# A change to a kernel

A Trainium2 kernel in Tile for eight cores. Each change is traced through the code before it is run; then its result is given, and at the end why.

## The inputs

From the reference program:

~~~python
kernel_name = 'mk_macaron_d1_jaxref_r8_d39879'
~~~

The reference program's inputs, by name, type and shape, before any split over the cores:

~~~text
L0_attn_x: bfloat16 [16, 256, 128]
L0_attn_Wq: bfloat16 [128, 128]
L0_attn_bq: bfloat16 [128]
L0_attn_Wk: bfloat16 [128, 128]
L0_attn_bk: bfloat16 [128]
L0_attn_Wv: bfloat16 [128, 128]
L0_attn_bv: bfloat16 [128]
L0_attn_Wo: bfloat16 [128, 128]
L0_attn_bo: bfloat16 [128]
L0_ffn_wqkv: bfloat16 [2, 128, 1536]
L0_ffn_q_scale: bfloat16 [2, 64]
L0_ffn_k_scale: bfloat16 [2, 64]
L0_ffn_wo: bfloat16 [2, 512, 128]
L0_ffn_ln_g: bfloat16 [2, 128]
L0_ffn_ln_b: bfloat16 [2, 128]
L0_ffn_w1: bfloat16 [2, 128, 682]
L0_ffn_b1: bfloat16 [2, 682]
L0_ffn_w2: bfloat16 [2, 341, 128]
L0_ffn_b2: bfloat16 [2, 128]
~~~

## The kernel

This version passes the check below. Parts that the changes do not touch are left out, as marked.

~~~python
import numpy as np
import ml_dtypes
import concourse.bass as bass
import concourse.tile as tile
from concourse import mybir
F32 = mybir.dt.float32
BF = mybir.dt.bfloat16
A = mybir.ActivationFunctionType
O = mybir.AluOpType
NCORE = 8
T = 256
HC = (114, 114, 113)
HO = (0, 114, 228)
HID = 341
def input_shard_spec():
    return {"L0_attn_x": (("core_a", "core_b", "hbm"), None, None)}
def _consts():
    bf = ml_dtypes.bfloat16
    p = np.arange(128)
    ident = np.eye(128, dtype=np.float32)
    cmat = ident - 1.0 / 128
    ones = np.full((128, 128), 1.0 / 128, np.float32)
    sel = (p[:, None] // 32 == p[None, :] // 32).astype(np.float32)
    i32 = (p[:, None] % 32 == np.arange(32)[None, :]).astype(np.float32)
    mk = np.zeros((128, 8, 128), np.float32)
    for s in range(8):
# ... lines 27 to 34 stand in the diff
    c1 = np.concatenate([sel, i32, mk.reshape(128, -1)], 1).astype(bf)
    half = np.arange(0, 64, 2, dtype=np.float64)
    inv = 1.0 / 10000.0 ** (half / 64)
    t = np.arange(T, dtype=np.float64)
    fr = inv[:, None] * t[None, :]
    base = (half + 0.4 * 64) / (1.4 * 64)
    sc = base[:, None] ** ((t[None, :] - T // 2) / 32.0)
    tabs = []
# ... lines 43 to 49 stand in the diff
class View:
    def __init__(self, vt, chain=()):
        self.vt, self.chain = vt, chain
    def _add(self, *step):
        return View(self.vt, self.chain + (step,))
    def __getitem__(self, i):
        return self._add("get", i)
    def rearrange(self, p, **kw):
        return self._add("rearrange", p, kw)
    def unsqueeze(self, d):
        return self._add("unsqueeze", d)
    def to_broadcast(self, sh):
        return self._add("to_broadcast", sh)
    def real(self):
        a = self.vt.tile
        for s in self.chain:
            if s[0] == "get":
                a = a[s[1]]
            elif s[0] == "rearrange":
                a = a.rearrange(s[1], **s[2])
            else:
                a = getattr(a, s[0])(s[1])
        return a
class VT(View):
    def __init__(self, tile_=None, psum=None, avail=0.0):
        self.vt, self.chain = self, ()
        self.tile, self.psum, self.avail = tile_, psum, avail
        self.writers, self.readers = [], []
        self.users = 0
        self.bank = None
def _real(a):
    return a.real() if isinstance(a, View) else a
class Op:
    def __init__(self, alts, reads, writes, tset, stream):
        self.alts, self.reads, self.writes, self.tset, self.stream = alts, reads, writes, tset, stream
# ... lines 85 to 91 left out
class Recorder:
    def __init__(self, nc, psum_pool):
        self.nc, self.pool = nc, psum_pool
        self.ops, self.stream = [], 0
    def psum(self, dt=F32):
        return VT(psum=dt)
    def emit(self, alts, out, ins, tset=None, after=()):
        outs_ = {o.vt for o in out}
        ins_ = {i.vt for i in ins if isinstance(i, View)}
        op = Op(alts, ins_, outs_, tset, self.stream)
        for p in after:
            op.preds[p] = True
        for t in ins_:
            for w in t.writers:
                if w is not op:
                    op.preds[w] = True
        for t in outs_:
            if t.readers or t in ins_:
                for p in t.readers + t.writers:
                    if p is not op:
                        op.preds[p] = True
                t.writers, t.readers = [], []
            elif t.psum is not None and t.writers:
                op.preds[t.writers[-1]] = True
        for t in ins_:
            t.readers.append(op)
        for t in outs_:
            t.writers.append(op)
        for t in ins_ | outs_:
            t.users += 1
        self.ops.append(op)
        return op
    def schedule(self, offset, seed=0, noise=0.0):
        rng = np.random.default_rng(seed)
        ops = self.ops
        pos = {o: i for i, o in enumerate(ops)}
        for o in ops:
            for p in o.preds:
                p.succs.append(o)
        for o in reversed(ops):
            best = 0.0
            for s in o.succs:
                best = max(best, s.prio + lat(o.alts[0][0], s.alts[0][0]))
            o.prio = best + min(a[1] for a in o.alts)
        for o in ops:
            o.prio += noise * rng.standard_normal()
        left = {o: len(o.preds) for o in ops}
# ... lines 139 to 145 stand in the diff
            cands = []
            nfree = sum(b is not None for b in banks)
            bank_t = sorted(b for b in banks if b is not None)
            for o in ready:
                need = sum(1 for t in o.writes if t.psum is not None and t.bank is None)
                if need > nfree:
                    continue
                base = max([0.0] + [t.avail for t in o.reads])
                if need:
                    base = max(base, bank_t[need - 1])
                opts = []
                for a in o.alts:
                    e = a[0]
                    rt = base
                    for p in o.preds:
                        rt = max(rt, fin[p][1] + lat(fin[p][0], e))
                    sw = 1283.0 if (e == "ACT" and o.tset and o.tset != cur) else 0.0
                    st = max(rt, eng[e] + sw)
                    opts.append((st + a[1], max(rt, eng[e]), st, a))
                f, key, st, a = min(opts, key=lambda z: z[0])
                cands.append((key, st, f, o, a))
            assert cands, "PSUM deadlock"
            k0 = min(c[0] for c in cands)
            e0 = min(cands, key=lambda c: (c[0], -(c[3].prio - offset * c[3].stream)))[4][0]
            cc = [c for c in cands if c[4][0] == e0 and c[0] <= k0 + 30]
            key, st, f, o, a = max(cc, key=lambda c: (c[3].prio - offset * c[3].stream, -pos[c[3]]))
            need = [t for t in o.writes if t.psum is not None and t.bank is None]
            for t in need:
                i = min((i for i in range(8) if banks[i] is not None), key=lambda i: banks[i])
# ... lines 175 to 177 left out
            if e == "ACT" and o.tset:
                cur = o.tset
            eng[e] = f if e != "SP" else st + 60
            fin[o] = (e, f)
            order.append((st, f, o, a))
            for t in o.reads | o.writes:
                t.users -= 1
                if t.psum is not None and t.users == 0:
                    banks[t.bank] = f + 160
            ready.remove(o)
            for s in o.succs:
                left[s] -= 1
                if not left[s]:
                    ready.append(s)
# ... lines 192 to 198 stand in the diff
                    t.tile = self.pool.tile([128, 512], t.psum, name=f"bk{t.bank}", tag=f"bk{t.bank}")
            if a[0] == "ACT" and o.tset and o.tset != cur:
                cur = o.tset
                self.nc.scalar.preload_act_table_set(cur)
            a[2]()
EXP = "natural_log_exp_and_others"
GELU = "gelu_and_others"
PECOL = 0.6
AFT = 2
def kernel(tc, ins, outs):
    nc = tc.nc
    V, S, G, PE = nc.vector, nc.scalar, nc.gpsimd, nc.tensor
    X = {k.replace("L0_", ""): v[tuple(slice(None) for _ in v.shape)] for k, v in ins.items()}
    out = outs[0]
    c0, c1, tab, km = _consts()
    d_c0 = nc.inline_tensor(c0, name="c_c0")
    d_c1 = nc.inline_tensor(c1, name="c_c1")
    d_tab = nc.inline_tensor(tab, name="c_tab")
    d_km = nc.inline_tensor(km, name="c_km")
    import contextlib
    with contextlib.ExitStack() as st:
        cp = st.enter_context(tc.sbuf_pool(name="const", bufs=1))
# ... lines 221 to 223 left out
        R = Recorder(nc, pB)
        named = {}
        def sb(shape, dt, name, avail=0.0):
            if name not in named:
                named[name] = VT(cp.tile(shape, dt, name=name), avail=avail)
                named[name].nm = name
            return named[name]
        xin = sb([128, 2, 2, 128], BF, "xin", 2600)
        C0 = sb([128, 384], BF, "c0", 3100)
        C1 = sb([128, 160], BF, "c1", 4400)
        mk = sb([128, 8, 128], BF, "mk", 7600)
        scr = sb([4, 64], BF, "scr", 4800)
# ... lines 236 to 242 stand in the diff
        w2 = [sb([128, 3, 128], BF, f"w2{l}", 9600 + 5000 * l) for l in range(2)]
        aw = sb([128, 4, 128], BF, "aw", 15500)
        kmt = sb([128, 4], F32, "kmt", 15500)
        def ld(o, i, e=nc.sync):
            e.dma_start(out=_real(o), in_=i)
        ld(xin.rearrange("p b n c -> p b (n c)"), X["attn_x"].rearrange("b (p n) c -> p b (n c)", n=2))
        ld(C0[:], d_c0[:, :], nc.scalar)
        for i, n in enumerate("qk"):
# ... lines 251 to 257 stand in the diff
        ld(b1r[:], X["ffn_b1"].unsqueeze(0), nc.gpsimd)
        ld(rows[4:5, :], X["attn_bq"].unsqueeze(0), nc.gpsimd)
        ld(rows[5:6, :], X["attn_bo"].unsqueeze(0), nc.gpsimd)
        ld(rows[6:7, :], X["attn_bv"].unsqueeze(0), nc.gpsimd)
        ld(mk[:], d_c1[:, 160:].rearrange("p (s k) -> p s k", s=8))
        for l in range(2):
            if l:
                ld(wq0[l][:], X["ffn_wqkv"][l, :, 0:1024])
                ld(wv0[l][:], X["ffn_wqkv"][l, :, 1024:1536])
            ld(wo[l][:], X["ffn_wo"][l].rearrange("(c p) d -> p c d", p=128))
            ld(w1r[l][:], X["ffn_w1"][l])
            for c in range(3):
                ld(w2[l][0 : HC[c], c, :], X["ffn_w2"][l, HO[c] : HO[c] + HC[c], :])
            ld(w2[l][113:114, 2, :], X["ffn_b2"][l : l + 1, :])
        for i, n in enumerate(("Wq", "Wk", "Wv", "Wo")):
            ld(aw[:, i, :], X["attn_" + n])
# ... lines 274 to 341 stand in the diff
            alts = []
            if act_n:
                alts.append(("ACT", 0.833 * act_n + 51, lambda: S.activation(_real(o), _real(i), A.Copy)))
            if dve:
                alts.append(("DVE", dve, lambda: V.tensor_copy(_real(o), _real(i))))
            if pool:
                alts.append(("POOL", pool, lambda: G.tensor_copy(_real(o), _real(i))))
# ... lines 349 to 356 stand in the diff
                for c in calls:
# ... lines 358 to 364 stand in the diff
                    dve=130,
                    pool=330,
                )
# ... lines 368 to 668 stand in the diff
~~~

## The check

Each version is built for the chip and then run in the instruction-level simulator with its race detector on. The run must end, and the outputs must be finite and agree with the reference within bounds. A version can fail by a data race, a semaphore race, a deadlock, NaN or inf, wrong values, a read of memory that it has not written, or a refusal by the build. The simulator fills memory that was never written with NaN and refuses most reads of bytes that still belong to an earlier tile. Tile gives a tile its slot at its first write; tiles of one tag take their slots in the order in which the code first writes them, while other ready work may be reordered; a deadlock over slots is found when the kernel is built.

## Change 1, to the kernel above

~~~diff
--- before.py
+++ after.py
@@ -27,8 +27,6 @@
         q = 32 * s + p % 32
         k0 = 0 if s < 4 else (64 if s < 6 else 128)
         key = k0 + np.arange(128)
-        if k0 == 64:
-            key = np.roll(key, 64)
         ok = (key[None, :] <= q[:, None]) & (q[:, None] <= key[None, :] + 64)
         mk[:, s, :] = np.where(ok, 0.0, -1e30)
     c0 = np.concatenate([ident, cmat, ones], 1).astype(bf)
@@ -43,7 +41,7 @@
     for s in (sc * 8.0, 1.0 / sc):
         for tr in (np.cos(fr), np.sin(fr)):
             tabs.append(np.tile(tr * s, (4, 1)))
-    tab = np.stack(tabs, 1).astype(bf)
+    tab = np.stack(tabs, 1).reshape(128, 4, 2, 128).transpose(0, 2, 1, 3).astype(bf)
     km = np.zeros((128, 4), np.float32)
     km[p, (p // 8) % 4] = 1.0
     return c0, c1, tab, km
@@ -139,7 +137,7 @@
         fin = {}
         eng = {"PE": 0.0, "ACT": 0.0, "DVE": 0.0, "POOL": 0.0, "SP": 0.0}
         banks = [0.0] * 8
-        cur = None
+        cur = EXP
         ready = [o for o in ops if not left[o]]
         order = []
         while ready:
@@ -192,7 +190,7 @@
         assert len(order) == len(ops)
         return order
     def issue(self, order):
-        cur = None
+        cur = EXP
         for st, f, o, a in order:
             for t in o.writes:
                 if t.psum is not None and t.tile is None:
@@ -236,7 +234,7 @@
         rows = sb([7, 128], BF, "rows", 8500)
         wq0 = [sb([128, 1024], BF, f"wqkr{l}", 4100 + 7000 * l) for l in range(2)]
         wv0 = [sb([128, 512], BF, f"wv{l}", 6000 + 6000 * l) for l in range(2)]
-        tabc = sb([128, 4, T], BF, "tabc", 5000)
+        tabc = sb([128, 2, 4, 128], BF, "tabc", 5000)
         b1r = sb([1, 2, 682], BF, "b1r", 9500)
         wo = [sb([128, 4, 128], BF, f"wo{l}", 8300 + 5000 * l) for l in range(2)]
         w1r = [sb([128, 682], BF, f"w1r{l}", 9000 + 5000 * l) for l in range(2)]
@@ -251,7 +249,7 @@
             ld(scr[2 * i : 2 * i + 2, :], X[f"ffn_{n}_scale"], nc.gpsimd)
         ld(wq0[0][:], X["ffn_wqkv"][0, :, 0:1024])
         ld(C1[:], d_c1[:, 0:160], nc.scalar)
-        ld(tabc[:], d_tab[:, :, :])
+        ld(tabc[:], d_tab[:, :, :, :])
         ld(wv0[0][:], X["ffn_wqkv"][0, :, 1024:1536])
         ld(rows[0:2, :], X["ffn_ln_g"], nc.gpsimd)
         ld(rows[2:4, :], X["ffn_ln_b"], nc.gpsimd)
@@ -274,68 +272,65 @@
         ld(kmt[:], d_km[:, :])
         ident, cmat, ones = C0[:, 0:128], C0[:, 128:256], C0[:, 256:384]
         sel, i32 = C1[:, 0:128], C1[:, 128:160]
-        one1 = sb([1, 1], BF, "one1")
-        V.memset(one1.real(), 1.0)
+        CH = [(b, h) for h in range(2) for b in range(2)]
         epsT = sb([128, 1], F32, "eps")
         V.memset(epsT.real(), 1e-5)
-        vaug, hsT, av = [], [], []
+        one2 = sb([33, 128], BF, "one2")
+        V.memset(one2.real(), 1.0)
+        b1b = [sb([33, 682], BF, f"b1b{l}") for l in range(2)]
+        for l in range(2):
+            V.memset(b1b[l].real(), 0.0)
+        vaug = [[sb([128, 8, 65], BF, f"v{b}{n}") for n in range(3)] for b in range(2)]
+        av = [[sb([128, 16, 9], BF, f"av{b}{n}") for n in range(2)] for b in range(2)]
         for b in range(2):
-            vs = [sb([128, 8, 65], BF, f"v{b}{n}") for n in range(3)]
             for n in range(3):
-                V.memset(vs[n][:, :, 64:65].real(), 1.0)
-            vaug.append(vs)
-            hh = [sb([128, T + 1], BF, f"hs{b}{n}") for n in range(2)]
-            hsT.append(hh)
-            V.memset(hh[0][64:128, 0:1].real(), 0.0)
-            V.memset(hh[0][0:64, T : T + 1].real(), 0.0)
-            for u in range(2):
-                o_ = sb([128, 2, T + 2], BF, f"oT{b}{u}")
-                V.memset(o_[:, :, 0:1].real(), 0.0)
-                V.memset(o_[:, :, T + 1 : T + 2].real(), 0.0)
-            for c in range(3):
-                g_ = sb([128, T + 2], BF, f"ga{b}{c}")
-                if c == 2:
-                    V.memset(g_[:, 1 : T + 1].real(), 1.0)
-                V.memset(g_[:, 0:1].real(), 0.0)
-                V.memset(g_[:, T + 1 : T + 2].real(), 0.0)
-            aa = [sb([128, 16, 9], BF, f"av{b}{n}") for n in range(2)]
+                G.memset(vaug[b][n][:, :, 64:65].real(), 1.0)
             for n in range(2):
-                V.memset(aa[n][:, :, 8:9].real(), 1.0)
-            av.append(aa)
+                G.memset(av[b][n][:, :, 8:9].real(), 1.0)
+        hsT, oTs, gas, xs, xbs, kq, rls = {}, {}, {}, {}, {}, {}, {}
+        for b, h in CH:
+            k = f"{b}{h}"
+            hsT[b, h] = [sb([128, 129], BF, f"hs{k}{n}") for n in range(2)]
+            if h == 0:
+                V.memset(hsT[b, h][0][64:128, 0:1].real(), 0.0)
+            V.memset(hsT[b, h][0][0:64, 128:129].real(), 0.0)
+            oTs[b, h] = sb([128, 4, 130], BF, f"oT{k}")
+            gas[b, h] = sb([128, 3, 130], BF, f"ga{k}")
+            V.memset(gas[b, h][:, 2, :].real(), 1.0)
+            for t_ in (oTs[b, h], gas[b, h]):
+                if h == 0:
+                    V.memset(t_[:, :, 0:1].real(), 0.0)
+                V.memset(t_[:, :, 129:130].real(), 0.0)
+            xs[b, h] = sb([128, 128], F32, f"x{k}")
+            xbs[b, h] = sb([128, 128], BF, f"xb{k}")
+            kq[b, h] = [sb([128, 2, 2, 128 + 64 * h], BF, f"qk{k}{u}") for u in range(2)]
+            rls[b, h] = sb([128, 48], F32, f"rl{k}")
         cols = sb([128, 7], F32, "cols")
         colb = sb([128, 7], BF, "colb")
         csc = sb([128, 2, 4], F32, "csc")
         screp = sb([4, 2, 4, 32], BF, "screp")
         w1 = [sb([128, 682], BF, f"w1{l}") for l in range(2)]
-        b1 = [sb([128, 6], F32, f"b1{l}") for l in range(2)]
         wqk = [[sb([128, 2, 128], BF, f"wqk{l}{u}") for u in range(4)] for l in range(2)]
-        tabs = {(l, i): sb([128, 2, 2, T], BF, f"tab{l}{i}") for l in range(2) for i in range(2)}
+        tabs = {(l, h): sb([128, 2, 2, 2, 128], BF, f"tab{l}{h}") for l in range(2) for h in range(2)}
         bop = sb([128, 1], F32, "bop")
-        rl = [sb([128, 96], F32, f"rl{b}") for b in range(2)]
         def d1(n):
             return 1.042 * n + 65
         def d2(n):
             return 0.521 * n + 65
-        def d4(n):
-            return 0.26 * n + 65
-        def act(o, i, f, n, tset=None, alts=(), **kw):
+        def act(o, i, f, n, tset=None, **kw):
             ns = 0.833 * n + 51 + (93 if any(isinstance(v, View) for v in kw.values()) else 0)
             def fn():
                 S.activation(_real(o), _real(i), f, **{k: _real(v) for k, v in kw.items()})
-            R.emit([("ACT", ns, fn)] + list(alts), [o], [i] + list(kw.values()), tset)
-        def tt(o, a, b, op, ns, pool=None, first=None, sq=None):
+            R.emit([("ACT", ns, fn)], [o], [i] + list(kw.values()), tset)
+        def tt(o, a, b, op, ns, pool=None, sq=None):
             alts = [("DVE", ns, lambda: V.tensor_tensor(_real(o), _real(a), _real(b), op=op))]
             if pool:
-                p = ("POOL", pool, lambda: G.tensor_tensor(_real(o), _real(a), _real(b), op=op))
-                alts = [p] if first == "POOL" else alts + [p]
+                alts.append(("POOL", pool, lambda: G.tensor_tensor(_real(o), _real(a), _real(b), op=op)))
             if sq:
                 alts.append(("ACT", sq, lambda: S.activation(_real(o), _real(a), A.Square)))
             return R.emit(alts, [o], [a, b])
-        def ts(o, a, s1, s2, ns, pool=None, **kw):
-            alts = [("DVE", ns, lambda: V.tensor_scalar(_real(o), _real(a), _real(s1), _real(s2), **kw))]
-            if pool:
-                alts.append(("POOL", pool, lambda: G.tensor_scalar(_real(o), _real(a), _real(s1), _real(s2), **kw)))
-            R.emit(alts, [o], [a, s1, s2])
+        def ts(o, a, s1, s2, ns, **kw):
+            R.emit([("DVE", ns, lambda: V.tensor_scalar(_real(o), _real(a), _real(s1), _real(s2), **kw))], [o], [a, s1, s2])
         def stt(o, a, s, b, ns, **kw):
             R.emit([("DVE", ns, lambda: V.scalar_tensor_tensor(_real(o), _real(a), _real(s), _real(b), **kw))], [o], [a, s, b])
         def copy(o, i, act_n=None, dve=None, pool=None):
@@ -349,8 +344,9 @@
             R.emit(alts, [o], [i])
         def mm(o, l, r, n, start=True, stop=True, **kw):
             return (o, [l, r], n, lambda: PE.matmul(_real(o), _real(l), _real(r), start=start, stop=stop, **kw))
-        def tr(o, i, n):
-            return (o, [i, ident], n, lambda: PE.transpose(_real(o), _real(i), ident.real()))
+        def tr(o, i, n, k=None):
+            id_ = ident if k is None else ident[0:k, 0:k]
+            return (o, [i, ident], n, lambda: PE.transpose(_real(o), _real(i), id_.real()))
         def pe(calls, conc=1, after=()):
             ns = sum(max(c[2], 32) for c in calls) * PECOL / conc
             def fn():
@@ -358,7 +354,7 @@
                     c[3]()
             return R.emit([("PE", ns, fn)], [c[0] for c in calls], [v for c in calls for v in c[1]], after=after)
         def setup_wqk(l):
-            for u in range(4):
+            for u in (0, 2, 1, 3):
                 copy(
                     wqk[l][u].rearrange("p j (h d) -> p j h d", h=4),
                     wq0[l][:, 256 * u : 256 * u + 256].rearrange("p (h j d) -> p j h d", h=4, j=2),
@@ -368,301 +364,322 @@
         def setup_scales():
             copy(screp[:].rearrange("p j r d -> p r j d"), scr[:].rearrange("p (j d) -> p j d", j=2).unsqueeze(1).to_broadcast([4, 4, 2, 32]), dve=130)
             pt = R.psum(BF)
-            pe([tr4(pt[:, 4 * j : 4 * j + 4], screp[:, j].rearrange("p r d -> p (r d)"), 4, 4) for j in range(2)])
+            pe([tr(pt[:, 4 * j : 4 * j + 4], screp[:, j].rearrange("p r d -> p (r d)"), 4, 4) for j in range(2)])
             copy(csc[:].rearrange("p j i -> p (j i)"), pt[:, 0:8], dve=75)
-        def tr4(o, i, k, n):
-            return (o, [i, ident], n, lambda: PE.transpose(_real(o), _real(i), ident[0:k, 0:k].real()))
         def setup_cols():
             pt = R.psum(BF)
-            pe([tr4(pt[:, 0:7], rows[:, :], 7, 7)])
+            pe([tr(pt[:, 0:7], rows[:, :], 7, 7)])
             copy(cols[:], pt[:, 0:7], dve=75)
             copy(colb[:], pt[:, 0:7], dve=75)
-        def setup_tab(l):
+        def setup_tab(l, h):
+            t_ = tabs[l, h]
             for i in range(2):
-                t_ = tabs[l, i]
                 ca = csc[:, 0, 2 * i + l : 2 * i + l + 1]
                 cb = csc[:, 1, 2 * i + l : 2 * i + l + 1]
-                ts(t_[:, :, 0, :], tabc[:, 2 * i : 2 * i + 2, :], ca, None, 210, op0=O.mult)
-                ts(t_[:, 0, 1, :], tabc[:, 2 * i, :], cb, None, 140, op0=O.mult)
-                ts(t_[:, 1, 1, :], tabc[:, 2 * i + 1, :], cb, -1.0, 140, op0=O.mult, op1=O.mult)
+                ts(t_[:, i, :, 0, :], tabc[:, h, 2 * i : 2 * i + 2, :], ca, None, 140, op0=O.mult)
+                ts(t_[:, i, 0, 1, :], tabc[:, h, 2 * i, :], cb, None, 110, op0=O.mult)
+                ts(t_[:, i, 1, 1, :], tabc[:, h, 2 * i + 1, :], cb, -1.0, 110, op0=O.mult, op1=O.mult)
         def setup_w1(l):
             ts(w1[l][:], w1r[l][:], cols[:, l : l + 1], None, 310, op0=O.mult)
-            pb = R.psum()
-            cs = []
-            for j in range(6):
-                n = HC[j % 3]
-                o = (j // 3) * HID + HO[j % 3]
-                cs.append(mm(pb[0:n, j : j + 1], w1r[l][:, o : o + n], colb[:, 2 + l : 3 + l], 64, True, False))
-                cs.append(mm(pb[0:n, j : j + 1], b1r[0:1, l, o : o + n], one1[:], 64, False, True))
-            pe(cs)
-            pbv = pb[:, 0:6].rearrange("p (a c) -> p a c", a=2)
-            b1v = b1[l][:].rearrange("p (a c) -> p a c", a=2)
-            copy(b1v[0:114, :, 0:2], pbv[0:114, :, 0:2], dve=75)
-            copy(b1v[0:113, :, 2:3], pbv[0:113, :, 2:3], dve=75)
+            lbc = sb([128, 33], BF, f"lbc{l}")
+            copy(lbc[:], colb[:, 2 + l : 3 + l].to_broadcast([128, 33]), dve=80)
+            for o in (0, HID):
+                pb = R.psum()
+                pe([
+                    mm(pb[0:33, 0:HID], lbc[:], w1r[l][:, o : o + HID], HID, True, False),
+                    mm(pb[0:33, 0:HID], one2[0:1, 0:33], b1r[0:1, l, o : o + HID], HID, False, True),
+                ])
+                hi = sb([33, HID], BF, f"b1h{l}{o}")
+                copy(hi[:], pb[0:33, 0:HID], dve=400)
+                copy(b1b[l][0:1, o : o + HID], hi[0:1, :], pool=300)
+                tt(b1b[l][32:33, o : o + HID], pb[32:33, 0:HID], hi[32:33, :], O.subtract, 420)
         def setup_attn():
             pb = R.psum()
             pe([mm(pb[:, 0:1], aw[:, 3, :], colb[:, 6:7], 64)])
             tt(bop[:], pb[:, 0:1], cols[:, 5:6], O.add, 75)
-        def norm(b, xb):
+        def norm(k, xb):
             pc = R.psum()
-            xc = pc[:, 0:T]
-            pe([mm(xc, cmat, xb, T)])
-            sq = sb([128, T], BF, f"nsq{b}")
-            act(sq[:], xc, A.Square, T)
+            xc = pc[:, 0:128]
+            pe([mm(xc, cmat, xb, 128)])
+            sq = sb([128, 128], BF, f"nsq{k}")
+            act(sq[:], xc, A.Square, 128)
             pv = R.psum()
-            pe([mm(pv[:, 0:T], ones, sq[:], T)])
-            lv = sb([128, T], F32, f"nlv{b}")
-            act(lv[:], pv[:, 0:T], A.Ln, T, EXP, bias=epsT[:])
-            rs = sb([128, T], F32, f"nrs{b}")
-            act(rs[:], lv[:], A.Exp, T, EXP, scale=-0.5)
+            pe([mm(pv[:, 0:128], ones, sq[:], 128)])
+            lv = sb([128, 128], F32, f"nlv{k}")
+            act(lv[:], pv[:, 0:128], A.Ln, 128, EXP, bias=epsT[:])
+            rs = sb([128, 128], F32, f"nrs{k}")
+            act(rs[:], lv[:], A.Exp, 128, EXP, scale=-0.5)
             return xc, rs
-        def shifted(pw, l_, rhs, n):
+        def shifted(pw, l_, rhs):
             cs = []
+            n = len(l_)
             for i, (w, r) in enumerate(zip(l_, rhs)):
-                cs.append(mm(pw[0:64, 0 : T + 1], w[:, 0:64], r[:, 1 : T + 2], T // 2, i == 0, i == n - 1))
-                cs.append(mm(pw[64:128, 0 : T + 1], w[:, 64:128], r[:, 0 : T + 1], T // 2, i == 0, i == n - 1))
+                cs.append(mm(pw[0:64, 0:129], w[:, 0:64], r[:, 1:130], 80, i == 0, i == n - 1))
+                cs.append(mm(pw[64:128, 0:129], w[:, 64:128], r[:, 0:129], 80, i == 0, i == n - 1))
             return cs
-        def ffn_layer(b, l, li, x, xb):
-            hs, hs2 = hsT[b]
+        def ffn_attention(b, h, l, li):
+            R.stream = h
+            k = f"{b}{h}"
+            hs, hs2 = hsT[b, h]
             vs = vaug[b]
-            ots = []
-            proj = {}
-            tts = {}
-            rr_ = {}
+            tts = []
+            pss = R.psum()
             for u in range(2):
-                pss = R.psum()
-                for i in range(2):
-                    w = u + 2 * i
-                    pp = R.psum()
-                    pe([mm(pp[:, T * j : T * j + T], wqk[l][w][:, j, :], hs[:, 0:T], T) for j in range(2)])
-                    q = sb([128, 2, T], BF, f"q{b}{w}")
-                    copy(q[:], pp[:].rearrange("p (j t) -> p j t", j=2), act_n=512, dve=598)
-                    sq = sb([128, 2, T], BF, f"sq{b}{w}")
-                    tt(sq[:], q[:], q[:], O.mult, d2(512), pool=1105, sq=520)
-                    pe([mm(pss[:, T * i : T * i + T], sel, sq[:, j, :], T, j == 0, j == 1) for j in range(2)])
-                    uw = sb([128, 2, 2, T], BF, f"uw{b}{w}")
-                    tt(uw[:], q[:].unsqueeze(1).to_broadcast([128, 2, 2, T]), tabs[l, i][:], O.mult, 600)
-                    t_ = sb([128, 2, T], BF, f"tt{b}{w}")
-                    tt(t_[:], uw[:, 0], uw[:, 1, ::-1, :], O.add, d2(512), pool=1105)
-                    tts[w] = t_
-                lr = sb([128, 2, T], F32, f"lr{b}{u}")
-                act(lr[:], pss[:].rearrange("p (i t) -> p i t", i=2), A.Ln, 512, EXP)
-                r0 = sb([128, 2, T], BF, f"r0{b}{u}")
-                act(r0[:], lr[:], A.Exp, 512, EXP, scale=-0.5)
-                r = sb([128, 2, T], BF, f"r{b}{u}")
-                ts(r[:], r0[:], 1e12, None, 200, op0=O.min)
-                rr_[u] = r
-            for n in range(2):
                 pp = R.psum()
-                pe([mm(pp[:], hs[:, 128 * n : 128 * n + 128], wv0[l][:], 512)])
-                copy(vs[n][:, :, 0:64], pp[:].rearrange("p (h d) -> p h d", h=8), act_n=512, dve=598)
-                h_ = slice(64, 128) if n == 0 else slice(0, 64)
-                copy(vs[2][h_, :, 0:64], vs[n][h_, :, 0:64], pool=550, dve=200)
+                ppv = pp[:].rearrange("p (i j t) -> p i j t", i=2, j=2)
+                pe([mm(ppv[:, i, j, :], wqk[l][u + 2 * i][:, j, :], hs[:, 0:128], 128) for i in range(2) for j in range(2)])
+                q = sb([128, 2, 2, 128], BF, f"q{k}{u}")
+                copy(q[:], ppv, act_n=512, dve=598)
+                sq = sb([128, 2, 2, 128], BF, f"sq{k}{u}")
+                tt(sq[:], q[:], q[:], O.mult, d2(512), pool=1105, sq=520)
+                po_ = pss[:, T * u : T * u + T].rearrange("p (i t) -> p i t", i=2)
+                pe([mm(po_, sel, sq[:, :, j, :], T, j == 0, j == 1) for j in range(2)])
+                uw = sb([128, 2, 2, 2, 128], BF, f"uw{k}{u}")
+                tt(uw[:], q[:].unsqueeze(2).to_broadcast([128, 2, 2, 2, 128]), tabs[l, h][:], O.mult, 600)
+                t_ = sb([128, 2, 2, 128], BF, f"tt{k}{u}")
+                tt(t_[:], uw[:, :, 0], uw[:, :, 1, ::-1, :], O.add, d2(512), pool=1105)
+                tts.append(t_)
+            lr = sb([128, 2, 2, 128], F32, f"lr{k}")
+            act(lr[:].rearrange("p u i t -> p (u i t)"), pss[:], A.Ln, 512, EXP)
+            r0 = sb([128, 2, 2, 128], BF, f"r0{k}")
+            act(r0[:], lr[:], A.Exp, 512, EXP, scale=-0.5)
+            r = sb([128, 2, 2, 128], BF, f"r{k}")
+            ts(r[:], r0[:], 1e12, None, 200, op0=O.min)
+            pp = R.psum()
+            pe([mm(pp[:], hs[:, 0:128], wv0[l][:], 512)])
+            copy(vs[h][:, :, 0:64], pp[:].rearrange("p (h d) -> p h d", h=8), act_n=512, dve=598)
+            o_, i_ = (vs[2][0:64], vs[0][64:128]) if h == 0 else (vs[2][64:128], vs[1][0:64])
+            R.emit([("SP", 200, lambda: nc.sync.dma_start(out=_real(o_), in_=_real(i_)))], [o_], [i_])
+            kt = kq[b, h]
+            k0 = 64 * h
+            aft = []
             for u in range(2):
-                qk = {}
-                aft = []
-                for i in range(2):
-                    w = u + 2 * i
-                    qk[i] = sb([128, 2, T], BF, f"qk{b}{w}")
-                    aft.append(tt(qk[i][:], tts[w][:], rr_[u][:, i].unsqueeze(1).to_broadcast([128, 2, T]), O.mult, d2(512), pool=1105))
-                aft = aft[:AFT]
-                pv = [R.psum() for _ in range(4)]
+                aft.append(tt(kt[u][:, :, :, k0 : k0 + 128], tts[u][:], r[:, u].unsqueeze(2).to_broadcast([128, 2, 2, 128]), O.mult, d2(512), pool=1105))
+                if h == 0:
+                    copy(kq[b, 1][u][:, 1, :, 0:64], kt[u][:, 1, :, 64:128], pool=200)
+            pb = [R.psum() for _ in range(4)]
+            pv = [p_[:, 0:T].rearrange("p (u q) -> p u q", u=2) for p_ in pb]
+            cs = []
+            for s in range(4):
+                for g in range(4):
+                    rr = slice(32 * g, 32 * g + 32)
+                    cs.append(mm(pv[g][:, :, 32 * s : 32 * s + 32], mk[rr, 4 * h + s, :], i32[rr, :].unsqueeze(1).to_broadcast([32, 2, 32]), 64,
+                                 s == 0, False, tile_position=(32 * g, 0)))
+            pe(cs, conc=4, after=aft[:1])
+            blocks = ((0, 0, 128),) if h == 0 else ((0, 0, 64), (64, 64, 128))
+            for u in range(2):
                 cs = []
-                for s in range(8):
-                    for g in range(4):
-                        rr = slice(32 * g, 32 * g + 32)
-                        cs.append(mm(pv[g][:, 32 * s : 32 * s + 32], mk[rr, s, :], i32[rr, :], 32, s == 0, False, tile_position=(32 * g, 0)))
-                pe(cs, conc=2.2, after=aft)
-                cs = []
-                for j in range(2):
-                    for m0, m1, k0, q0, q1 in ((0, 128, 0, 0, 128), (64, 128, 64, 128, 192), (0, 64, 128, 128, 192), (0, 128, 128, 192, 256)):
+                for c, q0, q1 in blocks:
+                    for j in range(2):
                         for g in range(4):
                             rr = slice(32 * g, 32 * g + 32)
-                            cs.append(mm(pv[g][m0:m1, q0:q1], qk[1][rr, j, k0 : k0 + m1 - m0], qk[0][rr, j, q0:q1], q1 - q0,
-                                         False, j == 1 and q0 == 192, tile_position=(32 * g, m0)))
-                pe(cs, conc=1.62)
-                Ps = []
+                            cs.append(mm(pv[g][:, u, q0:q1], kt[u][rr, 1, j, c : c + 128], kt[u][rr, 0, j, k0 + q0 : k0 + q1], max(q1 - q0, 100),
+                                         False, u == 1 and j == 1 and q1 == 128, tile_position=(32 * g, 0)))
+                pe(cs, conc=3.5)
+            Ps = []
+            for g in range(4):
+                P = sb([128, 2, 128], BF, f"P{k}{g}")
+                act(P[:], pv[g], A.Exp, T, EXP)
+                Ps.append(P)
+            on = [sb([128, 4, 64], BF, f"on{k}{u}") for u in range(2)]
+            pt = R.psum(BF)
+            for u in range(2):
+                po = R.psum()
+                pov = po[:, 0:260].rearrange("p (i d) -> p i d", i=4)
+                cs = []
                 for g in range(4):
-                    P = sb([128, T], BF, f"P{b}{u}{g}")
-                    act(P[:], pv[g][:, 0:T], A.Exp, T, EXP)
-                    Ps.append(P)
-                on = [sb([128, 4, 64], BF, f"on{b}{u}{n}") for n in range(2)]
-                for n in range(2):
-                    po = R.psum()
-                    pov = po[:, 0:260].rearrange("p (i d) -> p i d", i=4)
-                    cs = []
-                    for g in range(4):
-                        h = 4 * u + g
-                        if n == 0:
-                            cs.append(mm(pov[:, g, :], Ps[g][:, 0:128], vs[0][:, h, :], 80))
-                        else:
-                            cs.append(mm(pov[0:64, g, :], Ps[g][:, 128:192], vs[2][:, h, :], 60))
-                            cs.append(mm(pov[64:128, g, :], Ps[g][:, 192:256], vs[1][:, h, :], 60))
-                    pe(cs)
-                    c_ = 16 * li + 8 * n + 4 * u
-                    sl = rl[b][:, c_ : c_ + 4]
-                    R.emit([("DVE", 580, lambda on=on, pov=pov, sl=sl, n=n: (
-                        V.reciprocal(_real(sl), _real(pov[:, :, 64])),
-                        V.tensor_tensor(_real(on[n][:]), _real(pov[:, :, 0:64]),
-                                        _real(sl.unsqueeze(2).to_broadcast([128, 4, 64])), op=O.mult)))], [on[n], rlk(b)], [pov])
-                pt = R.psum(BF)
-                pe([tr(pt[:, 256 * c + 128 * n : 256 * c + 128 * n + 128], on[n][:, 2 * c : 2 * c + 2, :].rearrange("p e d -> p (e d)"), 128)
-                    for c in range(2) for n in range(2)])
-                oT = sb([128, 2, T + 2], BF, f"oT{b}{u}")
-                copy(oT[:, :, 1 : T + 1], pt[:, 0:512].rearrange("p (c t) -> p c t", c=2), act_n=512, dve=598)
-                ots += [oT[:, 0], oT[:, 1]]
+                    hd = 4 * u + g
+                    if h == 0:
+                        cs.append(mm(pov[:, g, :], Ps[g][:, u, :], vs[0][:, hd, :], 80))
+                    else:
+                        cs.append(mm(pov[0:64, g, :], Ps[g][:, u, 0:64], vs[2][:, hd, :], 60))
+                        cs.append(mm(pov[64:128, g, :], Ps[g][:, u, 64:128], vs[1][:, hd, :], 60))
+                pe(cs)
+                c_ = 8 * li + 4 * u
+                sl = rls[b, h][:, c_ : c_ + 4]
+                R.emit([("DVE", 560, lambda u=u, pov=pov, sl=sl: (
+                    V.reciprocal(_real(sl), _real(pov[:, :, 64])),
+                    V.tensor_tensor(_real(on[u][:]), _real(pov[:, :, 0:64]),
+                                    _real(sl.unsqueeze(2).to_broadcast([128, 4, 64])), op=O.mult)))], [on[u], rlk[b, h]], [pov])
+                pe([tr(pt[:, 256 * u + 128 * c : 256 * u + 128 * c + 128], on[u][:, 2 * c : 2 * c + 2, :].rearrange("p e d -> p (e d)"), 128) for c in range(2)])
+            oT = oTs[b, h]
+            copy(oT[:, :, 1:129], pt[:, 0:512].rearrange("p (c t) -> p c t", c=4), act_n=512, dve=598)
+            if h == 0:
+                copy(oTs[b, 1][:, :, 0:1], oT[:, :, 128:129], pool=90)
             pw = R.psum()
-            cs = shifted(pw, [wo[l][:, c, :] for c in range(4)], ots, 4)
-            pe(cs[:4])
-            pe(cs[4:])
-            tt(hs2[:], hs[:], pw[:, 0 : T + 1], O.add, d1(T))
-            y1 = hs2
-            xc, rs = norm(b, hs2[:, 0:T])
-            hn = sb([128, T], BF, f"hn{b}")
-            tt(hn[:], xc, rs[:], O.mult, d1(T))
-            gl = sb([128, 3, T], BF, f"gl{b}")
-            ga = [sb([128, T + 2], BF, f"ga{b}{c}") for c in range(3)]
+            cs = shifted(pw, [wo[l][:, c, :] for c in range(4)], [oT[:, c] for c in range(4)])
+            pe(cs)
+            tt(hs2[:], hs[:], pw[:, 0:129], O.add, d1(129))
+        rlk = {c: VT() for c in CH}
+        def ffn_in(b, h, l):
+            R.stream = h
+            k = f"{b}{h}"
+            hs2 = hsT[b, h][1]
+            xc, rs = norm(k, hs2[:, 0:128])
+            hn = sb([128, 128], BF, f"hn{k}")
+            tt(hn[:], xc, rs[:], O.mult, d1(128))
             pgs = []
-            for c in range(3):
-                n, o = HC[c], HO[c]
+            for cc in ((0, 1), (2,)):
                 pg = R.psum()
-                pe([
-                    mm(pg[0:n, 0:T], w1[l][:, HID + o : HID + o + n], hn[:], T),
-                    mm(pg[0:n, T : 2 * T], w1[l][:, o : o + n], hn[:], T),
-                ])
+                n = HC[cc[0]]
+                m = len(cc)
+                cs = []
+                for i, o in enumerate([HID + HO[c] for c in cc] + [HO[c] for c in cc]):
+                    cs.append(mm(pg[0:n, 128 * i : 128 * i + 128], b1b[l][:, o : o + n], one2[:], 128, True, False))
+                    cs.append(mm(pg[0:n, 128 * i : 128 * i + 128], w1[l][:, o : o + n], hn[:], 128, False, True))
+                pe(cs[: 2 * m])
+                pe(cs[2 * m :])
                 pgs.append(pg)
-            def gelus():
-                for c in range(3):
-                    n = HC[c]
-                    S.activation(_real(gl[0:n, c, :]), _real(pgs[c][0:n, 0:T]), A.Gelu, bias=_real(b1[l][0:n, 3 + c : 4 + c]))
+            return pgs
+        def ffn_gelu(h, pgs):
+            R.stream = h
+            gls = [sb([128, 3, 128], BF, f"gl{b}{h}") for b in range(2)]
+            def fn():
+                for b in range(2):
+                    p0, p1 = pgs[b]
+                    S.activation(_real(gls[b][0:114, 0:2, :].rearrange("p c t -> p (c t)")), _real(p0[0:114, 0:256]), A.Gelu)
+                    S.activation(_real(gls[b][0:113, 2, :]), _real(p1[0:113, 0:128]), A.Gelu)
+            R.emit([("ACT", 2 * 422, fn)], gls, [p_ for b in range(2) for p_ in pgs[b]], GELU)
+            return gls
+        def ffn_out(b, h, l, pgs, gl):
+            R.stream = h
+            hs, hs2 = hsT[b, h]
+            ga = gas[b, h]
+            x, xb = xs[b, h], xbs[b, h]
             if l:
-                stt(x[0:64, :], y1[0:64, 0:T], 0.5, x[0:64, :], d1(T), op0=O.mult, op1=O.add)
-                stt(x[64:128, :], y1[64:128, 1 : T + 1], 0.5, x[64:128, :], d1(T), op0=O.mult, op1=O.add)
-            R.emit([("ACT", 3 * 358, gelus)], [gl], pgs + [b1[l]], GELU)
-            for c in range(3):
-                n, o = HC[c], HO[c]
-                stt(ga[c][0:n, 1 : T + 1], pgs[c][0:n, T : 2 * T], b1[l][0:n, c : c + 1], gl[0:n, c, :], 400, op0=O.add, op1=O.mult)
+                stt(x[0:64, :], hs2[0:64, 0:128], 0.5, x[0:64, :], d1(128), op0=O.mult, op1=O.add)
+                stt(x[64:128, :], hs2[64:128, 1:129], 0.5, x[64:128, :], d1(128), op0=O.mult, op1=O.add)
+            tt(ga[0:114, 0:2, 1:129], pgs[0][0:114, 256:512].rearrange("p (c t) -> p c t", c=2), gl[0:114, 0:2, :], O.mult, d1(256))
+            tt(ga[0:113, 2, 1:129], pgs[1][0:113, 128:256], gl[0:113, 2, :], O.mult, d1(128))
             pw = R.psum()
-            K = (114, 114, 114)
+            K = 114
             if l:
-                pe([mm(pw[:, 0:T], w2[l][0 : K[c], c, :], ga[c][0 : K[c], 1 : T + 1], T, c == 0, c == 2) for c in range(3)])
-                stt(xb[:], pw[:, 0:T], 0.5, x[:], d1(T), op0=O.mult, op1=O.add)
-                stt(x[:], pw[:, 0:T], 0.5, x[:], d1(T), op0=O.mult, op1=O.add)
+                pe([mm(pw[:, 0:128], w2[l][0:K, c, :], ga[0:K, c, 1:129], 128, c == 0, c == 2) for c in range(3)])
+                stt(xb[:], pw[:, 0:128], 0.5, x[:], d1(128), op0=O.mult, op1=O.add)
+                stt(x[:], pw[:, 0:128], 0.5, x[:], d1(128), op0=O.mult, op1=O.add)
             else:
-                pe(shifted(pw, [w2[l][0 : K[c], c, :] for c in range(3)], [ga[c][0 : K[c], :] for c in range(3)], 3))
-                tt(hs[:], hs2[:], pw[:, 0 : T + 1], O.add, d1(T))
-        rlks = [VT(), VT()]
-        def rlk(b):
-            return rlks[b]
-        def ffn(b, x, xb, f):
-            xc, rs = norm(b, xb[:])
-            hs = hsT[b][0]
-            tt(hs[0:64, 0:T], xc[0:64], rs[0:64, :], O.mult, d1(T))
-            tt(hs[64:128, 1 : T + 1], xc[64:128], rs[64:128, :], O.mult, d1(T))
+                if h == 0:
+                    copy(gas[b, 1][0:114, :, 0:1], ga[0:114, :, 128:129], pool=90)
+                pe(shifted(pw, [w2[l][0:K, c, :] for c in range(3)], [ga[0:K, c] for c in range(3)]))
+                tt(hs[:], hs2[:], pw[:, 0:129], O.add, d1(129))
+        def ffn_start(b, h):
+            R.stream = h
+            xc, rs = norm(f"{b}{h}", xbs[b, h][:])
+            hs = hsT[b, h][0]
+            tt(hs[0:64, 0:128], xc[0:64], rs[0:64, :], O.mult, d1(128))
+            tt(hs[64:128, 1:129], xc[64:128], rs[64:128, :], O.mult, d1(128))
+            if h == 0:
+                copy(hsT[b, 1][0][64:128, 0:1], hs[64:128, 128:129], pool=90)
+        def ffn(f):
+            for b, h in CH:
+                ffn_start(b, h)
             for l in range(2):
-                ffn_layer(b, l, 2 * f + l, x, xb)
-        def attn(b, x):
-            xb = sb([128, T], BF, f"xb{b}")
-            xc, rs = norm(b, xb[:])
-            hn = sb([128, T], BF, f"hn{b}")
-            tt(hn[:], xc, rs[:], O.mult, d1(T))
+                for h in range(2):
+                    for b in range(2):
+                        ffn_attention(b, h, l, 2 * f + l)
+                    pgs = [ffn_in(b, h, l) for b in range(2)]
+                    gls = ffn_gelu(h, pgs)
+                    for b in range(2):
+                        ffn_out(b, h, l, pgs[b], gls[b])
+        kzs = {c: sb([128, 4, 128], BF, f"akz{c[0]}{c[1]}") for c in CH}
+        def attn(b, h):
+            R.stream = h
+            k = f"{b}{h}"
+            x, xb = xs[b, h], xbs[b, h]
+            xc, rs = norm(k, xb[:])
+            hn = sb([128, 128], BF, f"hn{k}")
+            tt(hn[:], xc, rs[:], O.mult, d1(128))
             pp = R.psum()
-            pe([mm(pp[:, 0:T], aw[:, 0, :], hn[:], T)])
-            qT = sb([128, T], BF, f"aq{b}")
-            act(qT[:], pp[:, 0:T], A.Identity, T, bias=cols[:, 4:5])
-            pk = R.psum()
-            pe([mm(pk[:, 0:T], aw[:, 1, :], hn[:], T)])
-            kz = [sb([128, T], BF, f"akz{b}{m}") for m in range(4)]
-            for m in range(4):
-                ts(kz[m][:], pk[:, 0:T], kmt[:, m : m + 1], None, d1(T), op0=O.mult)
+            pe([mm(pp[:, 0:128], aw[:, 0, :], hn[:], 128), mm(pp[:, 128:256], aw[:, 1, :], hn[:], 128)])
+            qT = sb([128, 128], BF, f"aq{k}")
+            act(qT[:], pp[:, 0:128], A.Identity, 128, bias=cols[:, 4:5])
+            kz = kzs[b, h]
+            tt(kz[:], pp[:, 128:256].unsqueeze(1).to_broadcast([128, 4, 128]), kmt[:].unsqueeze(2).to_broadcast([128, 4, 128]), O.mult, d1(512))
             vs = av[b]
             pv = R.psum()
-            for n in range(2):
-                pe([mm(pv[:, 128 * n : 128 * n + 128], hn[:, 128 * n : 128 * n + 128], aw[:, 2, :], 128)])
-            for n in range(2):
-                copy(vs[n][:, :, 0:8], pv[:, 128 * n : 128 * n + 128].rearrange("p (h d) -> p h d", h=16), act_n=128, dve=d1(128))
+            pe([mm(pv[:, 0:128], hn[:], aw[:, 2, :], 128)])
+            copy(vs[h][:, :, 0:8], pv[:, 0:128].rearrange("p (h d) -> p h d", h=16), act_n=128, dve=d1(128))
             sc = 1.0 / float(np.sqrt(8.0))
             Pt = {}
-            for mp in range(2):
+            for kh in range(h + 1):
                 for g in range(4):
                     r0, r1 = 32 * g, 32 * g + 32
                     ps = R.psum()
-                    pe([mm(ps[:, T * j : T * j + T], kz[2 * mp + j][r0:r1, 0:128], qT[r0:r1, :], T, tile_position=(r0, 0)) for j in range(2)])
-                    P = sb([128, 2, T], BF, f"aP{b}{mp}{g}")
-                    act(P[:], ps[:].rearrange("p (j t) -> p j t", j=2), A.Exp, 512, EXP, scale=sc)
-                    R.emit([("POOL", 310, lambda P=P: G.affine_select(_real(P[:, :, 0:128]), _real(P[:, :, 0:128]), [[0, 2], [1, 128]], O.is_ge, 0.0, base=0, channel_multiplier=-1))], [P], [P])
-                    for j in range(2):
-                        Pt[0, 4 * g + 2 * mp + j] = P[:, j, :]
-            for g in range(4):
-                r0, r1 = 32 * g, 32 * g + 32
-                ps = R.psum()
-                pe([mm(ps[:, 128 * m : 128 * m + 128], kz[m][r0:r1, 128:256], qT[r0:r1, 128:256], 128, tile_position=(r0, 0)) for m in range(4)])
-                P = sb([128, 4, 128], BF, f"aQ{b}{g}")
-                act(P[:], ps[:].rearrange("p (j t) -> p j t", j=4), A.Exp, 512, EXP, scale=sc)
-                R.emit([("POOL", 560, lambda P=P: G.affine_select(_real(P[:]), _real(P[:]), [[0, 4], [1, 128]], O.is_ge, 0.0, base=0, channel_multiplier=-1))], [P], [P])
-                for m in range(4):
-                    Pt[1, 4 * g + m] = P[:, m, :]
+                    pe([mm(ps[:, 128 * m : 128 * m + 128], kzs[b, kh][r0:r1, m, :], qT[r0:r1, :], 128, tile_position=(r0, 0)) for m in range(4)])
+                    P = sb([128, 4, 128], BF, f"aP{k}{kh}{g}")
+                    act(P[:], ps[:].rearrange("p (j t) -> p j t", j=4), A.Exp, 512, EXP, scale=sc)
+                    if kh == h:
+                        R.emit([("POOL", 560, lambda P=P: G.affine_select(_real(P[:]), _real(P[:]), [[0, 4], [1, 128]], O.is_ge, 0.0, base=0, channel_multiplier=-1))], [P], [P])
+                    for m in range(4):
+                        Pt[kh, 4 * g + m] = P[:, m, :]
+            po = R.psum()
+            pov = po[:, 0:144].rearrange("p (h d) -> p h d", h=16)
+            cs = []
+            for hd in range(16):
+                for kh in range(h + 1):
+                    cs.append(mm(pov[:, hd, :], Pt[kh, hd], vs[kh][:, hd, :], 50, kh == 0, kh == h))
+            pe(cs)
+            on = sb([128, 16, 8], BF, f"aon{k}")
+            sl = rls[b, h][:, 32:48]
+            R.emit([("DVE", 500, lambda: (
+                V.reciprocal(_real(sl), _real(pov[:, :, 8])),
+                V.tensor_tensor(_real(on[:]), _real(pov[:, :, 0:8]), _real(sl.unsqueeze(2).to_broadcast([128, 16, 8])), op=O.mult)))], [on, rlk[b, h]], [pov])
             oT = R.psum(BF)
-            oS = sb([128, T], BF, f"aoT{b}")
-            for n in range(2):
-                po = R.psum()
-                pov = po[:, 0:144].rearrange("p (h d) -> p h d", h=16)
-                cs = []
-                for h in range(16):
-                    cs.append(mm(pov[:, h, :], Pt[0, h][:, 128 * n : 128 * n + 128], vs[0][:, h, :], 50, True, n == 0))
-                    if n:
-                        cs.append(mm(pov[:, h, :], Pt[1, h], vs[1][:, h, :], 50, False, True))
-                pe(cs)
-                on = sb([128, 16, 8], BF, f"aon{b}{n}")
-                sl = rl[b][:, 64 + 16 * n : 80 + 16 * n]
-                R.emit([("DVE", 500, lambda on=on, pov=pov, sl=sl: (
-                    V.reciprocal(_real(sl), _real(pov[:, :, 8])),
-                    V.tensor_tensor(_real(on[:]), _real(pov[:, :, 0:8]), _real(sl.unsqueeze(2).to_broadcast([128, 16, 8])), op=O.mult)))], [on, rlk(b)], [pov])
-                pe([tr(oT[:, 128 * n : 128 * n + 128], on[:].rearrange("p h d -> p (h d)"), 128)])
-            copy(oS[:], oT[:, 0:T], dve=d1(T), act_n=T)
+            pe([tr(oT[:, 0:128], on[:].rearrange("p h d -> p (h d)"), 128)])
+            oS = sb([128, 128], BF, f"aoT{k}")
+            copy(oS[:], oT[:, 0:128], dve=d1(128), act_n=128)
             pw = R.psum()
-            pe([mm(pw[:, 0:T], aw[:, 3, :], oS[:], T)])
-            stt(xb[:], pw[:, 0:T], bop[:], x[:], 400, op0=O.add, op1=O.add)
-            stt(x[:], pw[:, 0:T], bop[:], x[:], 400, op0=O.add, op1=O.add)
-        mine = sb([128, 2, 2, 128], BF, "mine")
-        every = cp.tile([128, 8, 512], BF, name="every")
-        def stream(b):
-            R.stream = b
+            pe([mm(pw[:, 0:128], aw[:, 3, :], oS[:], 128)])
+            stt(xb[:], pw[:, 0:128], bop[:], x[:], 290, op0=O.add, op1=O.add)
+            stt(x[:], pw[:, 0:128], bop[:], x[:], 290, op0=O.add, op1=O.add)
+        mine = [sb([64, 2, 2, 128], BF, f"mine{h}") for h in range(2)]
+        every = [cp.tile([64, 8, 512], BF, name=f"every{h}") for h in range(2)]
+        def load_x(b):
+            R.stream = 0
             pt = R.psum(BF)
             pe([tr(pt[:, 128 * n : 128 * n + 128], xin[:, b, n, :], 128) for n in range(2)])
             ptv = pt[:, 0:T].rearrange("c (n p) -> c n p", n=2)
-            x = sb([128, T], F32, f"x{b}")
-            xb = sb([128, T], BF, f"xb{b}")
-            copy(xb[:].rearrange("c (p n) -> c n p", n=2), ptv, dve=d1(T))
-            copy(x[:].rearrange("c (p n) -> c n p", n=2), ptv, act_n=T)
-            ffn(b, x, xb, 0)
-            attn(b, x)
-            ffn(b, x, xb, 1)
+            for h in range(2):
+                copy(xbs[b, h][:].rearrange("c (p n) -> c n p", n=2), ptv[:, :, 64 * h : 64 * h + 64], dve=d1(128))
+                copy(xs[b, h][:].rearrange("c (p n) -> c n p", n=2), ptv[:, :, 64 * h : 64 * h + 64], act_n=128)
+        def store_x(b, h):
+            R.stream = h
             pt = R.psum(BF)
-            xfv = xb[:].rearrange("c (p n) -> c n p", n=2)
-            pe([tr(pt[:, 128 * n : 128 * n + 128], xfv[:, n, :], 128) for n in range(2)])
-            copy(mine[:, b].rearrange("p n c -> p (n c)"), pt[:, 0:T], dve=d1(T))
+            xfv = xbs[b, h][:].rearrange("c (p n) -> c n p", n=2)
+            pe([tr(pt[0:64, 128 * n : 128 * n + 128], xfv[:, n, :], 128) for n in range(2)])
+            copy(mine[h][:, b].rearrange("p n c -> p (n c)"), pt[0:64, 0:T], dve=d1(T))
+        load_x(0)
+        load_x(1)
         setup_wqk(0)
         setup_scales()
+        setup_tab(0, 0)
+        setup_tab(0, 1)
         setup_cols()
-        setup_tab(0)
         setup_w1(0)
         setup_wqk(1)
-        setup_tab(1)
+        setup_tab(1, 0)
+        setup_tab(1, 1)
         setup_w1(1)
         setup_attn()
-        stream(0)
-        stream(1)
-        order = R.schedule(1500.0)
+        ffn(0)
+        for b, h in CH:
+            attn(b, h)
+        ffn(1)
+        for b, h in CH:
+            store_x(b, h)
+        S.preload_act_table_set(EXP)
+        order = R.schedule(500.0)
         R.issue(order)
-        with tc.collective(replica_groups=[list(range(8))], shared_outs=[every[:]], sems=1) as cc:
-            (recv,) = cc.sems
-            cc.remote_dma_broadcast_einops(
-                every[:], mine.tile[:].rearrange("p b n c -> p (b n c)"), remote_sem=recv, repeat="R p f -> S p R f"
-            )
-            cc.wait_inc(recv, 16, acquire=[every[:]])
-        for r in range(8):
-            (nc.sync if r % 2 else nc.scalar).dma_start(
-                out=out[2 * r : 2 * r + 2].rearrange("b (p n) c -> p b (n c)", n=2),
-                in_=every[:, r, :].rearrange("p (b f) -> p b f", b=2),
-            )
+        with tc.collective(replica_groups=[list(range(8))], shared_outs=[e[:] for e in every], sems=2) as cc:
+            for h in range(2):
+                cc.remote_dma_broadcast_einops(
+                    every[h][:], mine[h].tile[:].rearrange("p b n c -> p (b n c)"), remote_sem=cc.sems[h], repeat="R p f -> S p R f"
+                )
+            for h in range(2):
+                cc.wait_inc(cc.sems[h], 16, acquire=[every[h][:]])
+        for h in range(2):
+            for r in range(8):
+                (nc.sync if r % 2 else nc.scalar).dma_start(
+                    out=out[2 * r : 2 * r + 2, 128 * h : 128 * h + 128].rearrange("b (p n) c -> p b (n c)", n=2),
+                    in_=every[h][:, r, :].rearrange("p (b f) -> p b f", b=2),
+                )
~~~

### Trace

1. The diff, in order.
 - `_consts`: the `np.roll` on masks with `k0 == 64` goes; `tab` becomes [128, 2, 4, 128].
 - `schedule` and `issue`: `cur` starts at `EXP`.
 - `tabc` is reshaped and its load follows.
 - Buffers become per chain (b, h), with 128 tokens each: `hs`, `oT`, `ga`, `x`, `xb`, `qk`, `rl`. `b1b` and `one2` replace `b1` and `one1`.
 - Helpers: `tr` absorbs `tr4`; `tt`, `ts` and `act` lose options.
 - `setup_tab` and `setup_w1` are rewritten.
 - The layer splits into `ffn_attention`, `ffn_in`, `ffn_gelu` and `ffn_out`. Edge columns are copied from half 0 to half 1. `vs[2]` is filled by DMA.
 - `attn` runs per half over key blocks `kh`.
 - The tail has `mine` and `every` per half, two semaphores and two broadcasts.

2. Masks against keys. For h=1, s=4 and 5 have keys 64..191; s=6 and 7 have 128..255. `kq[b, 1]` holds keys 64..255 at columns 0..191: 0:64 by `copy(kq[b, 1][u][:, 1, :, 0:64], kt[u][:, 1, :, 64:128])`, 64:192 by the `tt` with `k0 = 64`. Blocks `(0, 0, 64)` and `(64, 64, 128)` read keys 64..191 for queries 128..191 and keys 128..255 for the rest. The value tile must be in natural order: `vs[2][0:64]` comes from `vs[0][64:128]` and `vs[2][64:128]` from `vs[1][0:64]`. That matches the removed roll. Query columns 0:64 of the h=1 tile are never written; queries are read at `k0 + q0` ≥ 64.

3. Score accumulation. Each group g has its own bank and row tile. Only s=0 has `start=True`. Its output `pv[g][:, :, 0:32]` covers both u. The Trainium skill (PSUM page) says this clears the bits of the whole bank, so s=1..3 overwrite and the score matmuls add. Trip s=3 writes columns 96:128 for each u, so all 256 columns are seeded. The right side broadcasts `i32` to [32, 2, 32]. The final `stop` falls at u=1, j=1, q1=128.

4. Other shared banks. `pss` takes u=0 into 0:256 and u=1 into 256:512. Each u's j=0 and j=1 pair is emitted in one `pe`, so the second `start` clears bits only of a finished sum. In `ffn_in` each 128-column pair, bias then weight, closes before the next. `pov[0:64]` and `pov[64:128]`, like the two halves of `pw`, lie in different quadrants.

5. Tables. `uw` has axes [p, i, A, j, t]; `q.unsqueeze(2)` gives [p, i, 1, j, t]. `setup_tab` puts cos/sin at A and the channel half at j. The sum of `uw[:, :, 0]` and `uw[:, :, 1, ::-1, :]` gives q0·ca·cos − q1·cb·sin and q1·cb·cos + q0·ca·sin, as before. Does `q` have too many dims for the engine? Nominally four free dims. Its j step is 128 over a unit run of 128, so the last two merge into 256 and three remain: i, broadcast, run. `uw` and `tabs` are contiguous. Whether the builder merges them is not in the printed lines; this is a residual doubt.
 `tab` ends in a transpose before `astype`, which may keep a non-C memory order. The array's values by index are right; how `inline_tensor` serializes them is unseen.

6. Shift edges. `oT` column c holds token c−1 of its half. The top output column c reads column c+1, the bottom reads column c. So the h=1 bottom column 0 needs token 127, copied from `oT[:, :, 128:129]`. `ga` gets the same copy with rows 0:114, including the bias row 113, which is 1.0 because plane 2 was set to 1.0 throughout. `hs` column 0 for h=1 comes from `hs[64:128, 128:129]`. For h=0, column 0 is memset zero; column 129 is zero in all. The top of `hs` column 128 starts at zero and gains zero each layer, and no result uses it. Every read column has a writer.

7. Recorder order. An edge copy into `oTs[b, 1]` in layer 1 finds layer 0 readers and takes edges from them, then resets the lists. The later main copy sees no readers. Could it pass the old shifted matmuls? Its data come through `hs` for h=1, which those matmuls fed through `hs2`. The same chain closes `kq[b, 1]`, `vs[2]` and `gas[b, 1]`. Tile also tracks the actual accesses. In `ffn_start`, `CH` lists both h=0 chains first, so the `hs` edge precedes the main writes in emission.

8. Bias. `lbc` has 33 equal columns, so each of the 33 rows of `pb` holds the bias row. `hi` is its bf16 form; row 0 of `b1b` gets hi and row 32 gets pb − hi. Other rows are zeroed. With `one2` at ones, K=33 gives hi+lo. 341 fp32 are 1364 bytes, within a bank. The subtract reads one PSUM and one SBUF input, both at partition 32. The GpSimd copies touch only SBUF.

9. `gls` and `ga`. Bank 0 holds gates at 0:256 and values at 256:512; bank 1 gates at 0:128 and values at 128:256. `ffn_gelu` and `ffn_out` read those, with 114 and 113 rows. Unwritten rows above are not read, as K is 114 and row 113 of plane 2 is the 1.0 row.

10. Attention. `kzs[b, 0]` is emitted before h=1 because of `CH`. For h=1, kh=0 is left unmasked, kh=1 is cut by `affine_select`. Slots of `rls`: layers use 0:32 (last 28:32), attention 32:48. Identity on ACT and `tt` on DVE read different columns of one `pp` bank; the bank tracker orders them.

11. Could banks run out? `assert cands, "PSUM deadlock"` is the guard. An op takes banks only when its predecessors are done. Gelu holds two banks for each of two batches, four in all. Two h=1 masks could hold eight while waiting on h=0 keys if they outran h=0, but the 500 offset and data readiness favour h=0. The full simulation cannot be done by hand, and `lat` is left out. A small risk remains. The chosen order is issued unchanged, so a bank's next tile is written after all users of the former are issued.

12. `vs[2]` by SP. `eng` has `"SP"`, and `st + 60` handles it. The source carries column 64, memset to 1.0 by GpSimd earlier in program order; Tile waits on the DMA before the matmul reads it.

13. Tail. `store_x` transposes [128, 64] into `pt[0:64]`; `mine[h]` is [64, 2, 2, 128], fully written by two batches. Each broadcast has its own semaphore, so neither wait can be met by the other's increments. The count 16 stays although partitions halve; it previously covered one broadcast from each of the eight cores, and each semaphore still does. The output rows `128 * h : 128 * h + 128` with p=64 and n=2 match token 2p+n.

14. Space. Doubling the chains with halved lengths leaves `q`, `sq`, `uw`, `P` and `every` totals equal; `aP` is 24 KiB against the former 16 + 8. Growth is a few KiB for the bias tiles.

15. Weighing. No certain fault was found. The riskiest new access is half 1's read of tokens from half 0, closed by the three edge copies and the DMA into `vs[2]`. Residual doubts include the bank scheduling, the four-dim broadcast and the builder's two-broadcast collective. The forecast is a pass.

Verdict before the run: it passes the check (chance of passing: 75 in 100).

### Result

The version passed the check.

## Why change 1 passed

A near version read memory that it had not written, or went out of bounds:

~~~text
concourse.bass_interp.WorkerFailure: Worker process crashed during simulation: 1 (exit code 1), 2 (exit code 1), 3 (exit code 1), 4 (exit code 1), 5 (exit code 1), 6 (exit code 1), 7 (exit code 1), 8 (exit code 1)
Worker 1 raised RuntimeError: Attempt to read data for sbuf tensor ga00_189 (id: 43) accessed memory that's partially uninitialized
(The other workers' errors are in this exception's `raised`, and on stderr.)
~~~

From that version to this one:

~~~diff
--- before.py
+++ after.py
@@ -560,5 +560,5 @@
             else:
                 if h == 0:
-                    copy(gas[b, 1][:, :, 0:1], ga[:, :, 128:129], pool=90)
+                    copy(gas[b, 1][0:114, :, 0:1], ga[0:114, :, 128:129], pool=90)
                 pe(shifted(pw, [w2[l][0:K, c, :] for c in range(3)], [ga[0:K, c] for c in range(3)]))
                 tt(hs[:], hs2[:], pw[:, 0:129], O.add, d1(129))
@@ -669,5 +669,5 @@
             store_x(b, h)
         S.preload_act_table_set(EXP)
-        order = R.schedule(1500.0)
+        order = R.schedule(500.0)
         R.issue(order)
         with tc.collective(replica_groups=[list(range(8))], shared_outs=[e[:] for e in every], sems=2) as cc:
~~~

The place where the near version broke is the new edge copy from half 0 to half 1 in `ffn_out`. In `gas[b, 0]` the products fill planes 0 and 1 only on `ga[0:114, 0:2, 1:129]`. The memsets cover plane 2 whole, plus columns 0 and 129. Column 128 of planes 0 and 1 therefore has no writer on partitions 114 to 127: 28 elements.

The near version copied `ga[:, :, 128:129]`, all 128 partitions. Its run stopped with "sbuf tensor ga00_189 ... accessed memory that's partially uninitialized". The message names the tensor but not the reading instruction. The code leaves only the copy: the matmuls of both layers read `ga` on `0:K` with `K = 114`, where every element has a writer. The other line that differs, `R.schedule(500.0)` for `R.schedule(1500.0)`, changes the order among ready operations and gives those 28 elements no writer.

The passing line reads and writes `0:114`, exactly the rows the shifted matmuls consume. Row 113 is real data in planes 0 and 1. In plane 2 it is the 1.0 from `V.memset(gas[b, h][:, 2, :].real(), 1.0)`, paired with `ld(w2[l][113:114, 2, :]`. The bias thus also reaches half 1's column 0, which serves token 127.

The deciding rule is the check's own, repeated by the message: most reads of unwritten bytes are refused, this copy's among them.

On a chip. No chip run of this version is shown, and a pass in the simulator leaves that open.

The trace in hindsight. The forecast was right. Steps 6 and 9 decided it: step 6 noted that `ga`'s copy has "rows 0:114", and step 9 that rows above are unwritten. Step 9 credits only "as K is 114"; the edge copy is a second reader, kept safe by its own `0:114`, and the trace never tested that.

Step 14 is false. "leaves `q`, `sq`, `uw`, `P` and `every` totals equal" fails for `every`: one [128, 8, 512] bf16 tile took 8 KiB per partition, two [64, 8, 512] tiles take 16 KiB. So "Growth is a few KiB for the bias tiles" omits 8 KiB there, and also 1 KiB for the second `mine` tile and 2 KiB for the wider `kq[b, 1]` tiles. Step 15's list, "the three edge copies and the DMA into `vs[2]`", leaves out the copy of half 0's keys into `kq[b, 1]`, which step 2 had traced.

The pass settles, for the build and simulator, step 5's doubts about dims and table layout, step 11's bank doubt, which rested in part on the left-out `lat`, and step 15's doubt about the two-broadcast collective.

To carry over. When a split adds a copy of an edge column between tiles, check which partitions of that column have a writer, and limit the copy to the rows its consumers read.
